# A change to a kernel

A Trainium2 kernel in raw Bass. Each change is traced through the code before it is run; then its result is given, and at the end why.

## The reference

~~~python
import numpy as np
import jax
import jax.numpy as jnp
def _softmax(x, axis=-1):
    return jax.nn.softmax(x, axis=axis)
def _gelu(x):
    return jax.nn.gelu(x, approximate=True)
def _silu(x):
    return jax.nn.silu(x)
def _sigmoid(x):
    return jax.nn.sigmoid(x)
def _layernorm(x, axis=-1, eps=1e-05):
    m = jnp.mean(x, axis=axis, keepdims=True)
    v = jnp.var(x, axis=axis, keepdims=True)
    return (x - m) / jnp.sqrt(v + eps)
def _scatter_add(tgt, idx, src, axis=0):
    return tgt.at[idx].add(src)
def _segment_sum(src, seg, n):
    return jax.ops.segment_sum(src, seg, n)
kernel_name = 'mk_prb_d1_jaxref_r8_d7edf2'
def setup_inputs(seed: int=0):
    np.random.seed(seed)
    _w = jnp.asarray
    def _L0_attn_setup():
        import jax, jax.numpy as jnp
        import numpy as np
        B, S, E, H = (2, 256, 256, 16)
        D = E // H
        NEG = -1e+30
        def alibi_slopes(n_heads):
            return jnp.asarray(2.0 ** (-8.0 * np.arange(1, n_heads + 1) / n_heads), dtype=jnp.float32)
        key = jax.random.key(seed)
        ks = jax.random.split(key, 5)
        sc = 0.02
        return {'x': jax.random.normal(ks[0], (B, S, E), dtype=jnp.float32), 'Wq': jax.random.normal(ks[1], (E, E), dtype=jnp.float32) * sc, 'Wk': jax.random.normal(ks[2], (E, E), dtype=jnp.float32) * sc, 'Wv': jax.random.normal(ks[3], (E, E), dtype=jnp.float32) * sc, 'Wo': jax.random.normal(ks[4], (E, E), dtype=jnp.float32) * sc, 'bo': jnp.zeros((E,), dtype=jnp.float32)}
    _L0_attn_in = _L0_attn_setup()
    def _L0_ffn_setup():
        import jax, jax.numpy as jnp
        import numpy as np
        TOP_K = 2
        key = jax.random.key(seed)
        ks = jax.random.split(key, 4)
        G, S, F, E, H = (4, 256, 256, 8, 256)
        return {'x': jax.random.normal(ks[0], (G, S, F), dtype=jnp.float32), 'router_logits': jax.random.normal(ks[1], (F, E), dtype=jnp.float32) * 0.02, 'gating_einsum': jax.random.normal(ks[2], (E, 2, H, F), dtype=jnp.float32) * 0.02, 'linear': jax.random.normal(ks[3], (E, H, F), dtype=jnp.float32) * 0.02, 'per_expert_scale': jnp.ones((E,), dtype=jnp.float32), 'router_scale': jnp.ones((F,), dtype=jnp.float32)}
    _L0_ffn_in = _L0_ffn_setup()
    _d = {'L0_attn_x': _L0_attn_in['x'], 'L0_attn_Wq': _L0_attn_in['Wq'], 'L0_attn_Wk': _L0_attn_in['Wk'], 'L0_attn_Wv': _L0_attn_in['Wv'], 'L0_attn_Wo': _L0_attn_in['Wo'], 'L0_attn_bo': _L0_attn_in['bo'], 'L0_ffn_router_logits': _L0_ffn_in['router_logits'], 'L0_ffn_gating_einsum': _L0_ffn_in['gating_einsum'], 'L0_ffn_linear': _L0_ffn_in['linear'], 'L0_ffn_per_expert_scale': _L0_ffn_in['per_expert_scale'], 'L0_ffn_router_scale': _L0_ffn_in['router_scale']}
    _x0 = _d['L0_attn_x']
    _d['L0_attn_x'] = jax.random.normal(jax.random.fold_in(jax.random.key(seed), 1), (4, 1024, 256), dtype=_x0.dtype)
    del _x0
    return _d
def reference(L0_attn_x, L0_attn_Wq, L0_attn_Wk, L0_attn_Wv, L0_attn_Wo, L0_attn_bo, L0_ffn_router_logits, L0_ffn_gating_einsum, L0_ffn_linear, L0_ffn_per_expert_scale, L0_ffn_router_scale):
    def _L0_attn_ref(x, Wq, Wk, Wv, Wo, bo):
        import jax, jax.numpy as jnp
        import numpy as np
        B, S, E, H = (2, 256, 256, 16)
        D = E // H
        NEG = -1e+30
        def alibi_slopes(n_heads):
            return jnp.asarray(2.0 ** (-8.0 * np.arange(1, n_heads + 1) / n_heads), dtype=jnp.float32)
        b, s, e = x.shape
        q = (x @ Wq).reshape(b, s, H, D).transpose(0, 2, 1, 3)
        k = (x @ Wk).reshape(b, s, H, D).transpose(0, 2, 1, 3)
        v = (x @ Wv).reshape(b, s, H, D).transpose(0, 2, 1, 3)
        scores = jnp.einsum('bhqd,bhkd->bhqk', q, k)
        i = jnp.arange(s)[:, None]
        j = jnp.arange(s)[None, :]
        causal = j <= i
        scores = jnp.where(causal[None, None], scores, NEG)
        bias = alibi_slopes(H)[:, None, None] * (j - i).astype(jnp.float32)
        scores = scores + bias[None]
        scores = scores / jnp.sqrt(jnp.float32(D))
        w = jax.nn.softmax(scores, axis=-1)
        ctx = jnp.einsum('bhqk,bhkd->bqhd', w, v).reshape(b, s, e)
        return ctx @ Wo + bo
    def _L0_ffn_ref(x, router_logits, gating_einsum, linear, per_expert_scale, router_scale):
        import jax, jax.numpy as jnp
        import numpy as np
        TOP_K = 2
        G, S, F = x.shape
        E = router_logits.shape[-1]
        H = linear.shape[1]
        k = TOP_K
        dtype = x.dtype
        var = jnp.mean(jnp.square(x.astype(jnp.float32)), axis=-1, keepdims=True)
        router_input = x * jax.lax.rsqrt(var + 1e-06).astype(dtype)
        root_size = jax.lax.rsqrt(jnp.array(F, dtype=dtype))
        router_input = router_input * root_size * router_scale.astype(dtype)
        logits = jnp.einsum('gsd,de->gse', router_input, router_logits.astype(dtype))
        logits32 = logits.astype(jnp.float32)
        probs = jax.nn.softmax(logits32, axis=-1)
        _, choices = jax.lax.approx_max_k(logits32, k=k)
        indicator = jax.nn.one_hot(choices, E, dtype=probs.dtype).sum(axis=-2)
        renorm = jnp.sum(indicator * probs, axis=-1, keepdims=True)
        renorm = jnp.where(renorm > 0.0, renorm, 1.0)
        weights = probs / renorm
        x_flat = x.reshape((-1, F))
        batch_size = G * S
        choices_flat = choices.ravel()
        xs_order = choices_flat.argsort()
        xs_reverse_argsort = xs_order.argsort()
        xs_indices = jnp.repeat(jnp.arange(batch_size), k)[xs_order]
        sorted_xs = x_flat[xs_indices, :]
        choices_oh = jax.nn.one_hot(choices, num_classes=E, dtype=jnp.int32)
        tokens_per_expert = jnp.sum(choices_oh, axis=(0, 1, 2))
        combine_weights = (choices_oh.astype(jnp.float32) * jnp.expand_dims(weights, axis=2)).sum(axis=-1).astype(weights.dtype)
        w_gate = jnp.transpose(gating_einsum, (0, 3, 1, 2)).reshape(E, F, 2 * H)
        gate_out = jax.lax.ragged_dot(sorted_xs, w_gate.astype(dtype), group_sizes=tokens_per_expert)
        gate_out = gate_out.reshape(gate_out.shape[0], 2, H)
        activation = jax.nn.gelu(gate_out[:, 0, :]) * gate_out[:, 1, :]
        expert_outputs = jax.lax.ragged_dot(activation, linear.astype(dtype), group_sizes=tokens_per_expert)
        expert_indices = jnp.repeat(jnp.arange(E), tokens_per_expert, total_repeat_length=expert_outputs.shape[0])
        expert_outputs = expert_outputs * per_expert_scale.astype(expert_outputs.dtype)[expert_indices, None]
        out = expert_outputs[xs_reverse_argsort].reshape((G, S, k, -1))
        out = jnp.einsum('blkd,blk->bld', out, combine_weights, preferred_element_type=out.dtype)
        return out
    x = L0_attn_x
    xn = _layernorm(x, axis=-1)
    x = x + _L0_attn_ref(xn, L0_attn_Wq, L0_attn_Wk, L0_attn_Wv, L0_attn_Wo, L0_attn_bo) + _L0_ffn_ref(xn, L0_ffn_router_logits, L0_ffn_gating_einsum, L0_ffn_linear, L0_ffn_per_expert_scale, L0_ffn_router_scale)
    return x
_drawn_inputs = setup_inputs
def setup_inputs(seed=0):
    import zlib
    import numpy as np
    out = dict(_drawn_inputs(seed))
    spreads = {'L0_attn_bo': (0.0, 0.1),
     'L0_ffn_per_expert_scale': (1.0, 0.6),
     'L0_ffn_router_scale': (1.0, 0.6)}
    factors = {'L0_attn_Wq': 8.0,
     'L0_attn_Wk': 8.0,
     'L0_attn_Wv': 3.573,
     'L0_attn_Wo': 3.581,
     'L0_ffn_router_logits': 5.078,
     'L0_ffn_gating_einsum': 4.379,
     'L0_ffn_linear': 4.382}
    for name, (base, spread) in spreads.items():
        noise = np.random.default_rng([zlib.crc32(name.encode()), seed]).standard_normal(out[name].shape)
        drawn = base * np.exp(spread * noise) if base else spread * noise
        out[name] = jnp.asarray(drawn.astype(out[name].dtype))
    for name, factor in factors.items():
        out[name] = (out[name] * factor).astype(out[name].dtype)
    return out
~~~

## The kernel

This version passes the check below. Parts that the changes do not touch are left out, as marked.

~~~python
from contextlib import ExitStack
import concourse.bass as bass
from concourse import mybir
import numpy as np
P = 128
F32 = mybir.dt.float32
BF16 = mybir.dt.bfloat16
I32 = mybir.dt.int32
U32 = mybir.dt.uint32
U16 = mybir.dt.uint16
ALU = mybir.AluOpType
ACT = mybir.ActivationFunctionType
AX_X = mybir.AxisListType.X
ds = bass.ds
B, S, D = 4, 1024, 256
NH, HD = 16, 16
TOK = B * S
NT = TOK // P
DH = D // P
NQ = NH // 4
NE, HID = 8, 256
CH = 512
NC = TOK // CH
NST = 2 * TOK // P + NE
LN_EPS, RMS_EPS = 1e-5, 1e-6
NEG = -1e30
KT = S // P
Q_PART = [0, 1, 2, 0, 1, 0]
K_PART = [0, 0, 0, 1, 1, 2]
R_ALIBI = 6 * HD
R_MAX = R_ALIBI + 6
ROWS = R_MAX + 3
VW = HD + 1
SCALE = float(HD) ** -0.5
UNITS = [
    [(0, 0, 0, 512)],
    [(0, 0, 512, 512)],
    [(0, 1, 128, 384), (384, 3, 384, 128)],
    [(0, 1, 512, 512)],
    [(0, 2, 256, 256), (256, 6, 768, 256)],
    [(0, 2, 512, 512)],
    [(0, 3, 512, 512)],
    [(0, 4, 512, 512)],
    [(0, 5, 640, 384), (384, 7, 896, 128)],
]
# ... lines 46 to 51 stand in the diff
LEAD = 12
SLOTS = 4 * NU
FIRST_PART = 24
def slot_items():
    ahead1 = [(1, k) for k in range(LEAD, NI)]
    ahead2 = [(2, k) for k in range(LEAD)]
    out, done = [], 0
    for s in range(SLOTS):
        if s < FIRST_PART:
            upto = (s + 1) * len(ahead1) // FIRST_PART
            out.append(ahead1[done:upto])
            done = upto
        else:
            n = s - FIRST_PART
            out.append(ahead2[n:n + 1])
    return out
SLOT_ITEMS = slot_items()
assert sum(map(len, SLOT_ITEMS)) == NI
def project(nc, ins, scratch, keep):
    with ExitStack() as ctx:
        sb = lambda name, shape, dt=F32: ctx.enter_context(nc.sbuf_tensor(name, shape, dt))
        ps = lambda name, shape: ctx.enter_context(nc.psum_tensor(name, shape, F32))
        sem = lambda name: ctx.enter_context(nc.semaphore(name))
        w_qk = sb("w_qk", [P, DH, NQ, P])
        w_vr = sb("w_vr", [P, DH, D + NE])
        rscale = sb("rscale", [P, DH])
        ident, mhalf = keep["ident"], keep["mhalf"]
        x_in = sb("x_in", [P, 2, 4, D])
        xn = sb("xn", [P, 2, 4, D])
        stats = sb("stats", [P, 2, 4, 6])
        mv = sb("mv", [P, 2, 4, 2])
        veps = sb("veps", [P, 2, 4])
        rstd = sb("rstd", [P, 2, 4])
        rsq = sb("rsq", [P, 2, 4])
        xT = sb("xT", [P, 2, DH, CH])
        rest = sb("rest", [P, 2, CH])
        parts = sb("parts", [P, NQ, 3, CH], BF16)
        vt = sb("vt", [P, 2, 4, NQ, 4, VW])
        unused = sb("unused", [P, NST, 2], I32)
        tpsum = ps("tpsum", [P, DH, CH])
        qkpsum = ps("qkpsum", [P, 2, CH])
        vpsum = ps("vpsum", [P, 2, CH])
        weights_in = sem("weights_in")
        unused_set = sem("unused_set")
        const_set = sem("const_set")
        rweight_set = sem("rweight_set")
        ones_set = sem("ones_set")
        passed = sem("passed1")
        x_loaded = [sem(f"x_loaded{i}") for i in range(2)]
        x_stored = [sem(f"x_stored{i}") for i in range(2)]
        parts_stored = [sem(f"parts_stored{i}") for i in range(NQ)]
        v_stored = [sem(f"v_stored{i}") for i in range(2)]
        map_stored = sem("map_stored")
        dve_step = sem("dve_step")
        pool_step = sem("pool_step")
        mv_ready = sem("mv_ready")
        rstd_ready = sem("rstd_ready")
        xn_ready = sem("xn_ready")
        tp_ready = sem("tp_ready")
        xT0_ready = sem("xT0_ready")
        xT1_ready = sem("xT1_ready")
        qk_ready = sem("qk_ready")
        p1_ready = sem("p1_ready")
# ... lines 115 to 120 left out
        RING = 2
        def chunks(eng, body):
            with eng.Fori(0, NC // 2 - 1) as i:
# ... lines 124 to 130 left out
        def _(sp):
# ... lines 132 to 141 left out
            def stores(c, par, load):
                sp.wait_ge(xn_ready, c + 1)
                sp.dma_start(xn_rows[ds(c, 1)].rearrange("a p t d -> (a p) t d"), xn[:, par]).then_inc(x_stored[par], 16)
                if load:
                    sp.dma_start(x_in[:, par], x_rows[ds(c + 2, 1)].rearrange("a p t d -> (a p) t d")).then_inc(x_loaded[par], 16)
                for q in range(NQ):
                    sp.wait_ge(p3_ready, 4 * c + q + 1 + RING)
                    sp.dma_start(scratch["qk"][q].rearrange("a p t -> p a t")[:, :, ds(CH * c, CH)],
                                 parts[:, q]).then_inc(parts_stored[q], 16)
                sp.wait_ge(v_taken, 4 * c + 4 + RING)
                for q in range(NQ):
                    sp.dma_start(scratch["v"][q].rearrange("(t p) w -> p t w", p=P)[:, ds(4 * c, 4), :],
                                 vt[:, par, :, q].rearrange("p t h w -> p t (h w)")).then_inc(v_stored[par], 16)
            with sp.Fori(0, NC // 2 - 1) as i:
# ... lines 156 to 168 left out
        def _(pool):
            pool.sem_inc(p3_ready, RING)
# ... lines 171 to 175 left out
            pool.memset(vt[:, :, :, :, :, :].rearrange("p b t q h w -> p (b t q h) w")[:, :, HD:VW], 1.0).then_inc(ones_set, 1)
            pool.wait_ge(const_set, 2)
            STEPS = 3
            def rstds(c, par):
# ... lines 180 to 188 left out
                pool.tensor_tensor(keep["msq"][:, ds(4 * c, 4)], rsq[:, par], mv[:, par, :, 1], ALU.mult).then_inc(pool_step, 1)
# ... lines 190 to 200 left out
        def _(dve):
            dve.sem_inc(rest_ready, RING)
            dve.wait_ge(weights_in, 64)
            for dh in range(DH):
                last = dve.tensor_scalar(w_vr[:, dh, D:D + NE], w_vr[:, dh, D:D + NE], rscale[:, dh:dh + 1], None, ALU.mult)
            last.then_inc(rweight_set, 1)
            def normalise(c, par, i):
                dve.wait_ge(x_loaded[par], 16 * (i + 1))
                for t in range(4):
                    last = dve.bn_stats(stats[:, par, t], x_in[:, par, t])
                last.then_inc(dve_step, 1)
                dve.wait_ge(dve_step, c + 1)
                dve.sem_inc(passed, 1)
                for t in range(4):
                    last = dve.bn_aggr(mv[:, par, t], stats[:, par, t])
                last.then_inc(mv_ready, 1)
# ... lines 217 to 219 left out
                for t in range(4):
                    last = dve.tensor_scalar(xn[:, par, t], x_in[:, par, t], mv[:, par, t, 0:1],
                                             rstd[:, par, t:t + 1], ALU.subtract, ALU.mult)
                last.then_inc(xn_ready, 1)
# ... lines 224 to 228 left out
            def body(c, par, nxt, i):
                if nxt:
                    normalise(c + 1, 1 - par, i + par)
                for q in range(NQ):
# ... lines 233 to 236 left out
                    dve.wait_ge(rest_ready, n + 1 + RING)
# ... lines 238 to 242 left out
        def _(act):
            act.sem_inc(v_taken, RING)
            def evacuate(c, par):
                act.wait_ge(tp_ready, 2 * c + 1)
                act.activation(xT[:, par, 0], tpsum[:, 0], ACT.Copy).then_inc(xT0_ready, 1)
            evacuate(0, 0)
            act.wait_ge(ones_set, 1)
            def body(c, par, nxt, i):
                for q in range(NQ):
# ... lines 252 to 254 left out
                    act.activation(parts[:, q, 0], qkpsum[:, q % 2], ACT.Copy).then_inc(p1_ready, 1)
# ... lines 256 to 258 left out
                for t in range(4):
                    act.wait_ge(v_ready, 4 * c + t + 1)
                    act.activation(vt[:, par, t].rearrange("p q h w -> p (q h) w")[:, :, 0:HD],
                                   vpsum[:, t % 2, 0:D].rearrange("p (g w) -> p g w", w=HD), ACT.Copy)
                    act.activation(keep["logits"][:, ds(4 * c + t, 1), :].rearrange("p a e -> p (a e)"),
                                   vpsum[:, t % 2, D:D + NE], ACT.Copy).then_inc(v_taken, 1)
            chunks(act, body)
        @block.tensor
        def _(pe):
            pe.wait_ge(const_set, 2)
            def transposes(c, par):
                pe.wait_ge(xn_ready, c + 1)
                for dh in range(DH):
                    for t in range(4):
                        last = pe.transpose(tpsum[:, dh, t * P:(t + 1) * P], xn[:, par, t, dh * P:(dh + 1) * P], ident[:, :])
                    last.then_inc(tp_ready, 1)
# ... lines 275 to 277 left out
            def body(c, par, nxt, i):
                pe.wait_ge(xT0_ready, c + 1)
                pe.wait_ge(xT1_ready, c + 1)
                for q in range(NQ):
                    pe.wait_ge(rest_ready, 4 * c + q + 1)
                    for dh in range(DH):
                        last = pe.matmul(qkpsum[:, q % 2], w_qk[:, dh, q], xT[:, par, dh], start=dh == 0, stop=dh == DH - 1)
                    last.then_inc(qk_ready, 1)
                if nxt:
                    transposes(c + 1, 1 - par)
                for t in range(4):
                    pe.wait_ge(v_taken, 4 * c + t + 1)
                    for dh in range(DH):
                        last = pe.matmul(vpsum[:, t % 2, 0:D + NE], xT[:, par, dh, t * P:(t + 1) * P], w_vr[:, dh],
                                         start=dh == 0, stop=dh == DH - 1)
                    last.then_inc(v_ready, 1)
            chunks(pe, body)
def route(nc, ins, scratch, keep):
    with ExitStack() as ctx:
        sb = lambda name, shape, dt=F32: ctx.enter_context(nc.sbuf_tensor(name, shape, dt))
        sem = lambda name: ctx.enter_context(nc.semaphore(name))
        counts = ctx.enter_context(nc.psum_tensor("counts", [P, 2, CH], F32))
# ... lines 300 to 338 left out
        def _(sp):
# ... lines 340 to 342 left out
        def _(pool):
            pool.tensor_scalar(msqe[:, :], keep["msq"][:, :], RMS_EPS, None, ALU.add).then_inc(pool_step, 1)
            pool.wait_ge(pool_step, 1)
            pool.tensor_tensor(rms[:, :], msqe[:, :], keep["mhalf"][:, 0:NT], ALU.pow).then_inc(rms_ready, 1)
# ... lines 347 to 355 left out
            for k in range(2):
                for c in range(2):
                    pool.iota(keep["entries"][:, k, :, c], pattern=[[P, NT]], base=k * c * TOK, channel_multiplier=1).then_inc(pool_set, 1)
            mask = keep["mask"]
# ... lines 360 to 364 left out
        def _(pe):
# ... lines 366 to 371 left out
        def _(act):
# ... lines 373 to 375 left out
        def _(dve):
# ... lines 377 to 385 left out
            then(dve.tensor_tensor(logit[:, :, :], keep["logits"][:, :, :], per_expert(rms[:, :]), ALU.mult))
# ... lines 387 to 413 left out
            for k in range(2):
# ... lines 415 to 417 left out
                then(dve.tensor_tensor(keep["weight"][:, k], sk[:, :], pk[k][:, :], ALU.mult))
# ... lines 419 to 433 left out
            for k in range(2):
                then(dve.tensor_tensor(picked[:, :, :], pos[:, :, :].rearrange("p e t -> p t e"), chosen[k][:, :, :], ALU.mult))
                then(dve.tensor_reduce(slot_f[:, :], picked[:, :, :], AX_X, ALU.add))
                then(dve.tensor_copy(keep["slot"][:, k], slot_f[:, :]))
            then(dve.tensor_tensor(past[:, :, :], tile_no[:, :, :], ends[0:1, :].rearrange("p (a e) -> p a e", a=1).to_broadcast([1, NST, NE]), ALU.is_ge))
            then(dve.tensor_reduce(tile_f[:, :], past[:, :, :], AX_X, ALU.add))
            dve.tensor_scalar(keep["tile_expert"][:, :], tile_f[:, :], float(NE - 1), None, ALU.min).then_inc(routed, 1)
            dve.wait_ge(routed, 1)
def attend(nc, ins, scratch, keep):
    with ExitStack() as ctx:
        sb = lambda name, shape, dt=F32: ctx.enter_context(nc.sbuf_tensor(name, shape, dt))
        sem = lambda name: ctx.enter_context(nc.semaphore(name))
        qs = [sb(f"qs{i}", [ROWS, 4, S], BF16) for i in range(NQ)]
        ks = [sb(f"ks{i}", [ROWS, 4, S], BF16) for i in range(NQ)]
        vs = [sb(f"vs{i}", [P, KT, 4, VW]) for i in range(NQ)]
        probs = sb("probs", [P, PRING, 4, CH])
# ... lines 450 to 455 left out
        mpsum = ctx.enter_context(nc.psum_tensor("mpsum", [P, 2, S], F32))
        spsum = ctx.enter_context(nc.psum_tensor("spsum", [P, 2, CH], F32))
        cpsum = ctx.enter_context(nc.psum_tensor("cpsum", [P, 2, CH], F32))
        stack_in = [sem(f"stack_in{i}") for i in range(NQ)]
        const_in = sem("const_in")
        v_in = [sem(f"v_in{i}") for i in range(NQ)]
# ... lines 462 to 469 left out
        exp_done = sem("exp_done")
        masked = sem("masked")
        pv_done = sem("pv_done")
        ctx_taken = sem("ctx_taken")
# ... lines 474 to 476 left out
        RING = 2
# ... lines 478 to 481 left out
        def steps(eng, body):
            with eng.Fori(0, B - 1) as b:
                for hq in range(NQ):
                    body(NQ * b + hq, b, hq, lambda j: True)
            for hq in range(NQ):
                body(NQ * (B - 1) + hq, B - 1, hq, lambda j, hq=hq: hq + j < NQ)
# ... lines 488 to 490 left out
        def _(sp):
# ... lines 492 to 494 left out
            def load(b, hq):
                parts_of = scratch["qk"][hq]
                for r in range(len(Q_PART)):
                    for side, dst, part in ((0, qs[hq], Q_PART[r]), (1, ks[hq], K_PART[r])):
                        src = parts_of[part, 4 * HD * side:4 * HD * (side + 1), ds(S * b, S)]
                        sp.dma_start(dst[HD * r:HD * (r + 1), :, :], src.rearrange("(h d) t -> d h t", d=HD)).then_inc(stack_in[hq], 16)
                sp.dma_start(vs[hq][:, :, :, :].rearrange("p t h w -> p t (h w)"),
                             scratch["v"][hq][ds(S * b, S), :].rearrange("(t p) w -> p t w", p=P)).then_inc(v_in[hq], 16)
# ... lines 503 to 506 left out
            def tile_entries(t, par):
                sp.dma_start(entries[:, par], keep["entries"][:, :, ds(2 * t, 2), :]).then_inc(entries_in[par], 16)
                sp.dma_start(slots[:, par], keep["slot"][:, :, ds(2 * t, 2)]).then_inc(entries_in[par], 16)
# ... lines 510 to 514 left out
            def body(t, b, hq, has):
                par = hq % 2
                if has(3):
                    sp.wait_ge(pv_done, PRING + NU * t)
# ... lines 519 to 525 left out
            for i in range(2):
                sp.wait_ge(entries_out[i], 64 * (B * NQ // 2))
        @block.gpsimd
        def _(pool):
# ... lines 530 to 540 left out
            def mask_unit(n, u):
                if not DIAG[u]:
                    return
                wait_apart(pool, exp_done, 4 * n + 4 + RING)
                for c in DIAG[u]:
                    part = probs[:, u % PRING, :, c:c + P]
# ... lines 547 to 551 left out
        def _(dve):
            dve.sem_inc(m_taken, RING)
            dve.memset(cpsum[:, :, :], 0.0).then_inc(cleared, 1)
            def item(t, hq, k):
                n = NI * t + k
                slot = (NI * hq + k) % RING
                dve.wait_ge(m_taken, n + 1)
                wait_apart(dve, m_ready, n + 1)
                if k < NI - 1:
                    h, qt = ITEMS[k]
                    w = (qt + 1) * P
                    last = dve.tensor_tensor_reduce(junk[:, slot, 0:w], mpsum[:, slot, 0:w], keep["mask"][:, S - w:S], 1.0, 3 * NEG,
                                                    ALU.add, ALU.max, maxima[:, hq % 2, h, qt:qt + 1])
                    last.then_inc(m_taken, 1)
# ... lines 566 to 571 left out
                dve.wait_ge(m_taken, n + 1 + RING)
                dve.tensor_copy(parts[:, 1], mrest[:, :]).then_inc(max_step, 1)
                dve.wait_ge(max_step, 3 * t + 2)
                dve.tensor_tensor(parts[:, 2], mrest[:, :], parts[:, 1], ALU.subtract).then_inc(max_step, 1)
                dve.wait_ge(max_step, 3 * t + 3)
                dve.sem_inc(max_split, 1)
            for k in range(NI):
                item(0, 0, k)
            for k in range(LEAD):
                item(1, 1, k)
            def body(t, b, hq, has):
                for slot in SLOT_ITEMS:
                    for j, k in slot:
                        if has(j):
                            item(t + j, (hq + j) % NQ, k)
            steps(dve, body)
        @block.scalar
        def _(act):
            act.sem_inc(exp_done, RING)
            def exps(n, u, heads):
                for h in heads:
                    m = 4 * n + h
                    act.wait_ge(s_ready, m + 1)
                    if h == 0:
                        act.wait_ge(pv_done, n + 1)
                    act.activation(probs[:, u % PRING, h], spsum[:, h % 2], ACT.Exp, scale=SCALE).then_inc(exp_done, 1)
            exps(0, 0, range(4))
            def body(t, b, hq, has):
                for u in range(1, NU):
                    exps(NU * t + u, u, range(4))
                if has(1):
                    exps(NU * t + NU, 0, range(4))
                act.wait_ge(pv_done, NU * t + NU + PRING)
                act.activation(keep["ctxT"][:, ds(t, 1), 0:CH].rearrange("p a c -> p (a c)"), cpsum[:, 0], ACT.Copy)
                act.activation(keep["ctxT"][:, ds(t, 1), CH:S].rearrange("p a c -> p (a c)"), cpsum[:, 1], ACT.Copy).then_inc(ctx_taken, 1)
            steps(act, body)
        @block.tensor
        def _(pe):
            pe.sem_inc(pv_done, PRING)
            pe.sem_inc(ctx_taken, 1)
            pe.wait_ge(cleared, 1)
            pe.wait_ge(const_in, 16 * 2 * NQ)
            def item(t, b, hq, k):
                n = NI * t + k
                slot = (NI * hq + k) % RING
                if k == 0:
                    pe.wait_ge(stack_in[hq], 16 * STACK_DMAS * (b + 1))
                pe.wait_ge(m_taken, n + 1)
                if k < NI - 1:
                    h, qt = ITEMS[k]
                    w = (qt + 1) * P
                    for c in range(0, w, CH):
                        e = min(w, c + CH)
                        last = pe.matmul(mpsum[:, slot, c:e], qs[hq][0:R_MAX, h, qt * P:(qt + 1) * P], ks[hq][0:R_MAX, h, c:e],
                                         start=True, stop=True)
                    last.then_inc(m_ready, 1)
                else:
                    pe.wait_ge(m_taken, n + RING)
                    pe.transpose(mpsum[0:4 * KT, slot, 0:P], maxima[:, hq % 2].rearrange("p h q -> p (h q)"), keep["ident"][:, :]).then_inc(m_ready, 1)
            def scores(n, hq, u, h):
                m = 4 * n + h
                pe.wait_ge(exp_done, m + 1)
                for c, kt, q0, w in UNITS[u]:
# ... lines 635 to 653 stand in the diff
            for k in range(LEAD):
                item(1, 0, 1, k)
                if k % 3 == 0:
                    scores(0, 0, 0, k // 3)
            def body(t, b, hq, has):
                for j in range(1, NU + 1):
                    u, n = j % NU, NU * t + j
                    b1, hq1 = quad(b, hq, 1) if j == NU else (b, hq)
                    for h in range(4):
                        if j < NU or has(1):
                            if u == 0 and h == 0:
                                pe.wait_ge(mrow_in[hq1], 48 * (b1 + 1))
                            scores(n, hq1, u, h)
# ... lines 667 to 673 stand in the diff
    AHEAD = 6
    with ExitStack() as ctx:
        sb = lambda name, shape, dt=F32: ctx.enter_context(nc.sbuf_tensor(name, shape, dt))
        sem = lambda name: ctx.enter_context(nc.semaphore(name))
        w_gu = sb("w_gu", [P, NE * DH, 2 * HID])
        w_down = sb("w_down", [P, NE * DH, D])
        rows = sb("rows", [P, RR, D])
        from_row = sb("from_row", [P, RR, 2], I32)
        to_row = sb("to_row", [P, RR, 2], I32)
        xT = sb("xTs", [P, 2, DH, P])
        gate = sb("gate", [P, 2, HID])
        hid = sb("hid", [P, 2, HID])
        hT = sb("hT", [P, 2, DH, P])
        y = sb("y", [P, 2, D])
        tp = ctx.enter_context(nc.psum_tensor("tp", [P, 2, CH], F32))
        gu = ctx.enter_context(nc.psum_tensor("gu", [P, 2, CH], F32))
        hp = ctx.enter_context(nc.psum_tensor("hp", [P, 2, CH], F32))
        yp = ctx.enter_context(nc.psum_tensor("yp", [P, 2, CH], F32))
        w_in = sem("w_in")
        from_in = [sem(f"from_in{i}") for i in range(RR)]
        to_in = [sem(f"to_in{i}") for i in range(RR)]
        rows_in = [sem(f"rows_in{i}") for i in range(RR)]
        y_out = [sem(f"y_out{i}") for i in range(RR)]
        y_free, passed = sem("y_free"), sem("passed4")
        tp_ready, xT_ready = sem("tps_ready"), sem("xTs_ready")
        gu_ready, gate_ready, hid_ready = sem("gu_ready"), sem("gate_ready"), sem("hid_ready")
        hp_ready, hT_ready = sem("hp_ready"), sem("hT_ready")
        yp_ready, y_ready = sem("yp_ready"), sem("y_ready")
        block = ctx.enter_context(nc.Block())
        slot_map = scratch["map"].rearrange("(s p) c -> s p c", p=P)
        def tiles(eng, body):
            with eng.Fori(0, NST // 2) as i:
                for par in range(2):
                    body(2 * i + par, par, i)
        @block.sync
        def _(sp):
            for e in range(NE):
                sp.dma_start(w_gu[:, e * DH:(e + 1) * DH], ins["w_gu"][:, e * DH:(e + 1) * DH]).then_inc(w_in, 16)
                sp.dma_start(w_down[:, e * DH:(e + 1) * DH], ins["w_down"][:, e * DH:(e + 1) * DH]).then_inc(w_in, 16)
            sp.sem_inc(tp_ready, RR)
            sp.sem_inc(y_free, RR)
            def from_rows(s, m):
                sp.wait_ge(tp_ready, s + 1)
                sp.dma_start(from_row[:, m], slot_map[ds(s, 1)].rearrange("a p c -> (a p) c")).then_inc(from_in[m], 16)
            def to_rows(s, m):
                sp.wait_ge(y_free, s + 1)
                sp.dma_start(to_row[:, m], slot_map[ds(s, 1)].rearrange("a p c -> (a p) c")).then_inc(to_in[m], 16)
            for m in range(RR):
                from_rows(m, m)
            with sp.Fori(0, NST // RR - 1) as i:
                for m in range(RR):
                    from_rows(RR * (i + 1) + m, m)
                    to_rows(RR * i + m, m)
            for m in range(RR):
                to_rows(NST - RR + m, m)
        @block.gpsimd
        def _(pool):
            def gather(s, m, i):
                pool.wait_ge(from_in[m], 16 * (i + 1))
                pool.sem_inc(passed, 1)
                pool.indirect_dma_start(rows[:, m], None, scratch["xn"],
                                        bass.IndirectOffsetOnAxis(ap=from_row[:, m, 0:1].bitcast(U32), axis=0)).then_inc(rows_in[m], 16)
# ... lines 736 to 748 left out
            with pool.Fori(0, turns) as i:
# ... lines 750 to 759 left out
        def _(act):
            def xT_copy(s, par):
                act.wait_ge(tp_ready, s + 1 + RR)
                act.activation(xT[:, par].rearrange("p a t -> p (a t)"), tp[:, par, 0:D], ACT.Copy).then_inc(xT_ready, 1)
# ... lines 764 to 766 left out
            def store(s, par):
                act.wait_ge(yp_ready, s + 1)
                act.wait_ge(y_free, s + 1 + RR - 2)
                act.activation(y[:, par], yp[:, par, 0:D], ACT.Copy).then_inc(y_ready, 1)
# ... lines 771 to 775 left out
            with act.Fori(0, NST // 2 - 2) as i:
# ... lines 777 to 786 left out
                store(s, s % 2)
        @block.vector
        def _(dve):
            def body(s, par, i):
                dve.wait_ge(gate_ready, s + 1)
                dve.tensor_tensor(hid[:, par], gu[:, par, HID:2 * HID], gate[:, par], ALU.mult).then_inc(hid_ready, 1)
                dve.wait_ge(hp_ready, s + 1)
                dve.tensor_copy(hT[:, par].rearrange("p a t -> p (a t)"), hp[:, par, 0:HID]).then_inc(hT_ready, 1)
            tiles(dve, body)
        @block.tensor
        def _(pe):
            pe.wait_ge(w_in, 16 * 2 * NE)
            def rows_T(s, m, i):
                pe.wait_ge(rows_in[m], 16 * (i + 1))
                for dh in range(DH):
                    last = pe.transpose(tp[:, m % 2, dh * P:(dh + 1) * P], rows[:, m, dh * P:(dh + 1) * P], keep["ident"][:, :])
                last.then_inc(tp_ready, 1)
            def gate_up(s, par):
                e = pe.value_load(keep["tile_expert"][0:1, ds(s, 1)], min_val=0, max_val=NE - 1)
                pe.wait_ge(xT_ready, s + 1)
                for dh in range(DH):
                    last = pe.matmul(gu[:, par], xT[:, par, dh], w_gu[:, ds(e * DH + dh, 1)].rearrange("p a c -> p (a c)"),
                                     start=dh == 0, stop=dh == DH - 1)
                last.then_inc(gu_ready, 1)
            def hidden_T(s, par):
                pe.wait_ge(hid_ready, s + 1)
                for dh in range(DH):
                    last = pe.transpose(hp[:, par, dh * P:(dh + 1) * P], hid[:, par, dh * P:(dh + 1) * P], keep["ident"][:, :])
                last.then_inc(hp_ready, 1)
            def down(s, par):
                e = pe.value_load(keep["tile_expert"][0:1, ds(s, 1)], min_val=0, max_val=NE - 1)
                pe.wait_ge(hT_ready, s + 1)
                for dh in range(DH):
                    last = pe.matmul(yp[:, par, 0:D], hT[:, par, dh], w_down[:, ds(e * DH + dh, 1)].rearrange("p a c -> p (a c)"),
                                     start=dh == 0, stop=dh == DH - 1)
                last.then_inc(yp_ready, 1)
            rows_T(0, 0, 0)
            gate_up(0, 0)
            rows_T(1, 1, 0)
            gate_up(1, 1)
            hidden_T(0, 0)
            rows_T(2, 2, 0)
            with pe.Fori(0, NST // RR - 1) as i:
                for j in range(2, 2 + RR):
                    s, par = RR * i + j, j % 2
                    gate_up(s, par)
                    hidden_T(s - 1, 1 - par)
                    rows_T(s + 1, (j + 1) % RR, i + (j + 1) // RR)
                    down(s - 2, par)
            gate_up(NST - 2, 0)
            hidden_T(NST - 3, 1)
            rows_T(NST - 1, RR - 1, NST // RR - 1)
            down(NST - 4, 0)
            gate_up(NST - 1, 1)
            hidden_T(NST - 2, 0)
            down(NST - 3, 1)
            hidden_T(NST - 1, 1)
            down(NST - 2, 0)
            pe.wait_ge(y_ready, NST - 2)
            down(NST - 1, 1)
def combine(nc, ins, scratch, keep, out):
    with ExitStack() as ctx:
# ... lines 849 to 855 stand in the diff
        xr = sb("xr", [P, PB, 2, D])
        wts = sb("wts", [P, PB, 2, 2])
        inv = sb("inv", [P, 2, NH])
        ctxn = sb("ctxn", [P, 2, NH, HD])
        ctxnT = sb("ctxnT", [P, 2, 2, D])
        yk = sb("yk", [P, PB, 2, 2, D])
        xb = sb("xb", [P, 2, 2, D])
        acc = sb("acc", [P, 3, 2, D])
        done = sb("done", [P, 2, 2, D])
        sumsT = ctx.enter_context(nc.psum_tensor("sumsT", [P, 2, CH], F32))
        backT = ctx.enter_context(nc.psum_tensor("backT", [P, 2, CH], F32))
        proj = ctx.enter_context(nc.psum_tensor("proj", [P, 2, CH], F32))
        w_in = sem("wo_in")
# ... lines 869 to 874 stand in the diff
        x_rows = ins["x"].rearrange("(g p) d -> p g d", p=P)
        y_rows = [scratch["y"][k * TOK:(k + 1) * TOK].rearrange("(g p) d -> p g d", p=P) for k in range(2)]
        out_rows = out.rearrange("(g p) d -> p g d", p=P)
        RING = 2
        def pairs(eng, body):
            with eng.Fori(0, B - 1) as b:
                for p in range(1, PB + 1):
                    body(b, p)
            for p in range(1, PB + 1):
                body(B - 1, p)
        def exists(b, p):
            return not isinstance(b, int) or PB * b + p < NP
        @block.sync
        def _(sp):
            sp.dma_start(w_o[:, :, :], ins["w_o"]).then_inc(w_in, 16)
            sp.dma_start(bias[:, :], ins["bo"].partition_broadcast(P)).then_inc(w_in, 16)
            for i in range(2):
# ... lines 892 to 898 stand in the diff
                sp.dma_start(wts[:, p], keep["weight"][:, :, ds(g, 2)]).then_inc(loaded[p], 16)
            def store(b, p):
                sp.wait_ge(pair_done, PB * b + p + 1 + RING)
                sp.dma_start(out_rows[:, ds(2 * (PB * b + p), 2), :], done[:, p % 2]).then_inc(out_done[p % 2], 16)
            for p in range(PB):
                load(0, p)
            with sp.Fori(0, B - 1) as b:
                for p in range(PB):
                    store(b, p)
                    load(b + 1, p)
            for p in range(PB):
                store(B - 1, p)
            for i in range(2):
                sp.wait_ge(out_done[i], 16 + 16 * (NP // 2))
        @block.gpsimd
        def _(pool):
            pool.wait_ge(w_in, 32)
            with pool.Fori(0, B) as b:
                for p in range(PB):
                    pool.wait_ge(loaded[p], 16 * LOADS * (b + 1))
                    pool.wait_ge(pair_done, PB * b + p + 1)
                    pool.tensor_tensor(xb[:, p % 2], xr[:, p], bias[:, :].rearrange("p (a d) -> p a d", a=1).to_broadcast([P, 2, D]), ALU.add).then_inc(xb_ready, 1)
        @block.tensor
        def _(pe):
            pe.sem_inc(norm_ready, 1)
# ... lines 924 to 930 stand in the diff
                        last = pe.transpose(sumsT[:, t, P * q:P * (q + 1)], sums[:, p, q, P * t:P * (t + 1)], keep["ident"][:, :])
                last.then_inc(sumsT_ready, 1)
            def turn_back(b, p):
                p, b = p % PB, b + p // PB
                pe.wait_ge(norm_ready, PB * b + p + 2)
                for t in range(2):
                    for dh in range(DH):
                        last = pe.transpose(backT[:, p % 2, D * t + P * dh:D * t + P * (dh + 1)],
                                            ctxn[:, t].rearrange("p h w -> p (h w)")[:, P * dh:P * (dh + 1)], keep["ident"][:, :])
                last.then_inc(backT_ready, 1)
            def project_pair(b, p):
                p, b = p % PB, b + p // PB
                pe.wait_ge(ctxnT_ready, PB * b + p + 1)
                for t in range(2):
                    for dh in range(DH):
                        last = pe.matmul(proj[:, p % 2, D * t:D * (t + 1)], ctxnT[:, p % 2, t, P * dh:P * (dh + 1)], w_o[:, dh],
                                         start=dh == 0, stop=dh == DH - 1)
                last.then_inc(proj_ready, 1)
            turn(0, 0)
            turn_back(0, 0)
            turn(0, 1)
            def body(b, p):
                if exists(b, p):
                    turn_back(b, p)
                    if exists(b, p + 1):
                        turn(b, p + 1)
                project_pair(b, p - 1)
# ... lines 958 to 968 stand in the diff
            dve.wait_ge(w_in, 32)
            def normalise(b, p):
                p, b = p % PB, b + p // PB
                n = PB * b + p
                dve.wait_ge(sumsT_ready, n + 1)
                heads = sumsT[:, :, :].rearrange("p t (h w) -> p t h w", w=32)
                for t in range(2):
                    dve.reciprocal(inv[:, t], heads[:, t, :, HD]).then_inc(inv_ready, 1)
                if not isinstance(b, int) or n > 0:
                    dve.wait_ge(backT_ready, n)
                dve.wait_ge(inv_ready, 2 * n + 2)
                for t in range(2):
                    last = dve.tensor_tensor(ctxn[:, t], heads[:, t, :, 0:HD],
                                             inv[:, t].rearrange("p (h a) -> p h a", a=1).to_broadcast([P, NH, HD]), ALU.mult)
                last.then_inc(norm_ready, 1)
            def total_up(b, p):
                p, b = p % PB, b + p // PB
                n = PB * b + p
                dve.wait_ge(proj_ready, n + 1)
                dve.wait_ge(xb_ready, n + 1)
                dve.tensor_tensor(acc[:, 0].rearrange("p t d -> p (t d)"), proj[:, p % 2], xb[:, p % 2].rearrange("p t d -> p (t d)"), ALU.add).then_inc(acc_ready, 1)
                dve.wait_ge(acc_ready, n + 1)
                dve.wait_ge(loaded[p], 16 * LOADS * (b + 1))
                for t in range(2):
                    dve.scalar_tensor_tensor(acc[:, 1, t], yk[:, p, 0, t], wts[:, p, 0, t:t + 1], acc[:, 0, t], ALU.mult, ALU.add).then_inc(one_ready, 1)
                dve.wait_ge(out_done[p % 2], 16 * (PB // 2 * b + p // 2 + 1))
                for t in range(2):
                    dve.wait_ge(one_ready, 2 * n + t + 1)
                    last = dve.scalar_tensor_tensor(done[:, p % 2, t], yk[:, p, 1, t], wts[:, p, 1, t:t + 1], acc[:, 1, t], ALU.mult, ALU.add)
                last.then_inc(pair_done, 1)
            normalise(0, 0)
            normalise(0, 1)
            def body(b, p):
                if exists(b, p + 1):
                    normalise(b, p + 1)
                total_up(b, p - 1)
            pairs(dve, body)
def build(nc, ins, out):
    with ExitStack() as ctx:
        sb = lambda name, shape, dt=F32: ctx.enter_context(nc.sbuf_tensor(name, shape, dt))
        keep = {
            "ident": sb("ident", [P, P]),
            "mhalf": sb("mhalf", [P, NT]),
            "mask": sb("mask", [P, S]),
            "msq": sb("msq", [P, NT]),
            "logits": sb("logits", [P, NT, NE]),
            "weight": sb("weight", [P, 2, NT]),
            "slot": sb("slot", [P, 2, NT], I32),
            "entries": sb("entries", [P, 2, NT, 2], I32),
            "tile_expert": sb("tile_expert", [1, NST], I32),
            "ctxT": sb("ctxT", [P, B * NQ, S]),
        }
        scratch = {
            "xn": nc.dram_tensor("xn_rows", [TOK, D], F32).ap(),
            "qk": nc.dram_tensor("qk_parts", [NQ, 3, P, TOK], BF16).ap(),
            "v": nc.dram_tensor("v_rows", [NQ, TOK, 4 * VW], F32).ap(),
            "map": nc.dram_tensor("slot_map", [NST * P, 2], I32).ap(),
            "y": nc.dram_tensor("expert_rows", [2 * TOK + NST * P, D], F32).ap(),
        }
        project(nc, ins, scratch, keep)
        route(nc, ins, scratch, keep)
        attend(nc, ins, scratch, keep)
        experts(nc, ins, scratch, keep)
        combine(nc, ins, scratch, keep, out)
# ... lines 1033 to 1035 left out
def constants():
    slopes = (2.0 ** (-8.0 * np.arange(1, NH + 1) / NH)).astype(np.float32)
    parts, rest = [], slopes.copy()
    for _ in range(3):
# ... lines 1040 to 1050 left out
def kernel(L0_attn_x, L0_attn_Wq, L0_attn_Wk, L0_attn_Wv, L0_attn_Wo, L0_attn_bo, L0_ffn_router_logits,
# ... lines 1052 to 1082 left out
    return r.results[0]["out"].reshape(B, S, D)
~~~

## The check

Each version is built for the chip and then run in the instruction-level simulator with its race detector on. The run must end, and the outputs must be finite and agree with the reference within bounds. A version can fail by a data race, a semaphore race, a deadlock, NaN or inf, wrong values, a read of memory that it has not written, or a refusal by the build. The simulator fills memory that was never written with NaN and refuses most reads of bytes that still belong to an earlier tile.

## Change 1, to the kernel above

~~~diff
--- before.py
+++ after.py
@@ -46,6 +46,13 @@
 NU = len(UNITS)
 DIAG = [[c for c, kt, q0, _ in u if q0 == kt * P] for u in UNITS]
 MASKED = [sum(map(len, DIAG[:u])) for u in range(NU + 1)]
+def pv_halves(unit):
+    diagonal = [(c, kt, q0, P) for c, kt, q0, _ in unit if q0 == kt * P]
+    if diagonal:
+        return [(c + P, kt, q0 + P, w - P) for c, kt, q0, w in unit if w > P], diagonal
+    (c, kt, q0, w), = unit
+    return [(c, kt, q0, w // 2)], [(c + w // 2, kt, q0 + w // 2, w // 2)]
+PV = [pv_halves(u) for u in UNITS]
 PRING = 3
 ITEMS = [(h, qt) for h in range(4) for qt in (7, 0, 6, 1, 5, 2, 4, 3)]
 NI = len(ITEMS) + 1
@@ -635,19 +642,21 @@
                     last = pe.matmul(spsum[:, h % 2, c:c + w], ks[hq][:, h, kt * P:(kt + 1) * P], qs[hq][:, h, q0:q0 + w],
                                      start=True, stop=True)
                 last.then_inc(s_ready, 1)
-            def weighted(n, t, b, hq, u):
-                pe.wait_ge(exp_done, 4 * n + 4 + RING)
-                if DIAG[u]:
+            def weighted(n, t, b, hq, u, half):
+                if half == 0:
+                    pe.wait_ge(exp_done, 4 * n + 4 + RING)
+                    if u == 0:
+                        pe.wait_ge(v_in[hq], 16 * (b + 1))
+                        pe.wait_ge(ctx_taken, t + 1)
+                elif DIAG[u]:
                     pe.wait_ge(masked, MASKED[NU] * t + MASKED[u + 1])
-                if u == 0:
-                    pe.wait_ge(v_in[hq], 16 * (b + 1))
-                    pe.wait_ge(ctx_taken, t + 1)
-                for c, kt, q0, w in UNITS[u]:
-                    half = q0 // CH
+                for c, kt, q0, w in PV[u][half]:
+                    bank = q0 // CH
                     for h in range(4):
-                        last = pe.matmul(cpsum[32 * h:32 * h + VW, half, q0 - half * CH:q0 - half * CH + w], vs[hq][:, kt, h], probs[:, u % PRING, h, c:c + w],
-                                         start=kt == 0, stop=kt == (3 if half == 0 else 7), tile_position=(0, 32 * h), skip_group_check=True)
-                last.then_inc(pv_done, 1)
+                        last = pe.matmul(cpsum[32 * h:32 * h + VW, bank, q0 - bank * CH:q0 - bank * CH + w], vs[hq][:, kt, h], probs[:, u % PRING, h, c:c + w],
+                                         start=kt == 0 and half == 0, stop=kt == (3 if bank == 0 else 7), tile_position=(0, 32 * h), skip_group_check=True)
+                if half == 1:
+                    last.then_inc(pv_done, 1)
             for k in range(NI):
                 item(0, 0, 0, k)
             pe.wait_ge(mrow_in[0], 48)
@@ -667,7 +676,8 @@
                         for ahead, k in SLOT_ITEMS[4 * (j - 1) + h]:
                             if has(ahead):
                                 item(t + ahead, *quad(b, hq, ahead), k)
-                    weighted(n - 1, t, b, hq, j - 1)
+                        if h % 2 == 1:
+                            weighted(n - 1, t, b, hq, j - 1, h // 2)
             steps(pe, body)
 def experts(nc, ins, scratch, keep):
     RR = 4
@@ -849,7 +859,7 @@
         sb = lambda name, shape, dt=F32: ctx.enter_context(nc.sbuf_tensor(name, shape, dt))
         sem = lambda name: ctx.enter_context(nc.semaphore(name))
         NP, PB = NT // 2, KT // 2
-        LOADS = 5
+        LOADS = 4
         w_o = sb("w_o", [P, DH, D])
         bias = sb("bias", [P, D])
         sums = sb("sums", [P, PB, NQ, 2 * P])
@@ -869,6 +879,7 @@
         loaded = [sem(f"loaded{i}") for i in range(PB)]
         out_done = [sem(f"out_done{i}") for i in range(2)]
         sumsT_ready, inv_ready, norm_ready = sem("sumsT_ready"), sem("inv_ready"), sem("norm_ready")
+        staged = sem("staged")
         backT_ready, ctxnT_ready, proj_ready = sem("backT_ready"), sem("ctxnT_ready"), sem("proj_ready")
         xb_ready, acc_ready, one_ready, pair_done = sem("xb_ready"), sem("acc_ready"), sem("one_ready"), sem("pair_done")
         block = ctx.enter_context(nc.Block())
@@ -892,7 +903,6 @@
                 sp.sem_inc(out_done[i], 16)
             def load(b, p):
                 g = 2 * (PB * b + p)
-                sp.dma_start(sums[:, p], keep["ctxT"][:, ds(NQ * b, NQ), 2 * P * p:2 * P * (p + 1)]).then_inc(loaded[p], 16)
                 sp.dma_start(xr[:, p], x_rows[:, ds(g, 2), :]).then_inc(loaded[p], 16)
                 for k in range(2):
                     sp.dma_start(yk[:, p, k], y_rows[k][:, ds(g, 2), :]).then_inc(loaded[p], 16)
@@ -924,7 +934,7 @@
             pe.wait_ge(w_in, 32)
             def turn(b, p):
                 p, b = p % PB, b + p // PB
-                pe.wait_ge(loaded[p], 16 * LOADS * (b + 1))
+                pe.wait_ge(staged, PB * b + p + 1)
                 pe.wait_ge(norm_ready, PB * b + p + 1)
                 for t in range(2):
                     for q in range(NQ):
@@ -958,11 +968,22 @@
             pairs(pe, body)
         @block.scalar
         def _(act):
-            with act.Fori(0, B) as b:
-                for p in range(PB):
+            def stage(b, p):
+                p, b = p % PB, b + p // PB
+                act.activation(sums[:, p], keep["ctxT"][:, ds(NQ * b, NQ), 2 * P * p:2 * P * (p + 1)], ACT.Copy).then_inc(staged, 1)
+            stage(0, 0)
+            stage(0, 1)
+            def turned(b, p):
                     act.wait_ge(backT_ready, PB * b + p + 1)
                     act.wait_ge(pair_done, PB * b + p + 1)
                     act.activation(ctxnT[:, p % 2].rearrange("p t c -> p (t c)"), backT[:, p % 2], ACT.Copy).then_inc(ctxnT_ready, 1)
+                    if exists(b, p + 2):
+                        stage(b, p + 2)
+            with act.Fori(0, B - 1) as b:
+                for p in range(PB):
+                    turned(b, p)
+            for p in range(PB):
+                turned(B - 1, p)
         @block.vector
         def _(dve):
             dve.sem_inc(pair_done, RING)
~~~

### Trace

1. The diff, hunk by hunk.
   - `pv_halves`/`PV`: splits each unit's (column, kt, q0, w) list into two halves.
   - `weighted(..., half)`: the waits on `exp_done`, `v_in`, `ctx_taken`, `masked` are divided by half; the matmul into `cpsum` gets `start=kt == 0 and half == 0`; `pv_done` rises only on half 1.
   - The body calls `weighted` after h=1 and h=3.
   - `LOADS` goes 5 to 4; semaphore `staged` is added; the SP copy of `keep["ctxT"]` into `sums` is removed; `turn` waits on `staged`.
   - ScalarE gains `stage`, which fills `sums`, and `turned`, with a peeled last trip.

2. `PV` by hand.
   - Units 0: (0,0,0,512), q0 = 0 = kt*P, so half 0 = (128,0,128,384), half 1 = (0,0,0,128).
   - Unit 1: (0,0,512,512), no diagonal; halves (0,0,512,256) and (256,0,768,256).
   - Unit 2: half 0 = (128,1,256,256), since (384,3,384,128) has w = P; half 1 = (0,1,128,128),(384,3,384,128).
   - Unit 3: (0,1,512,512), split 256/256.
   - Unit 4: half 0 = (128,2,384,128),(384,6,896,128); half 1 = (0,2,256,128),(256,6,768,128).
   - Units 5, 6: 256/256. Unit 7: (0,4,512,512) is diagonal, since 4*128 = 512: half 0 = (128,4,640,384), half 1 = (0,4,512,128).
   - Unit 8: half 0 = (128,5,768,256), half 1 = (0,5,640,128),(384,7,896,128).
   - Every half is non-empty, so `last` is bound. Single-tuple unpacking serves units 1, 3, 5, 6, each with one entry. Coverage equals the old columns.

3. Do the start flags keep the accumulation right? Unit 0 half 0 has start=True on bank 0 columns 128–511; half 1 has start=False on columns 0–127. The Trainium skill's PSUM page says a `first_mm` matmul clears the bits of the whole 2 KiB bank on the quadrants it writes, so columns 0–127 have clear bits after half 0 and the half 1 matmul overwrites. Heads h sit at 32h, separate quadrants, each started by its own matmul. VW = 17 partitions rounds to one quadrant.
   Unit 1 half 0 starts bank 1 columns 0–255; half 1 with start False overwrites columns 256–511. If half 1 had kept start=True it would clear the bits of the first part, which would then lose its sum; the flag avoids this. Later units accumulate with kt ≥ 1. Unit 2's kt=1 on 128–511 finds bits set. In the next step t, the bits are all cleared again at unit 0 and unit 1. Columns in bank 0 from 0–127 receive only kt=0, written in half 1: stale bits are cleared in half 0 by then. Good.
   `stop` appears early in bank 0, with kt=3 in unit 2 before unit 4's kt=2, and in bank 1 with kt=7 in unit 8, as formerly. `skip_group_check=True` stands. A read of pending data is gated by `pv_done`, not by stop.

4. Does the simulator object to start=False where memory was not written? `dve.memset(cpsum[:, :, :], 0.0)` with `pe.wait_ge(cleared, 1)` covers all of it.

5. Are the waits of each half enough? Half 0 of diagonal units excludes the diagonal columns c..c+P. GpSimd's `part = probs[:, u % PRING, :, c:c + P]` masks only these columns after `exp_done`. Half 0 reads the other columns after the same `exp_done` wait, so it overlaps the masking on disjoint bytes. Entry ranges: unit 2, mask columns 0–127 and 384–511; half 0 reads 128–383. Unit 4: masks 0–127, 256–383; half 0 reads 128–255 and 384–511. Unit 8: masks 0–127 and 384–511, half 0 reads 128–383. Disjoint. Half 1 of a diagonal unit waits `masked`; half 1 of a non-diagonal unit follows half 0's `exp_done` wait on the same queue.
   Matmul reads of `probs` finish before `pv_done` since the skill says MATMULs complete in program order; ScalarE's rewrite waits `pv_done` ≥ n+1 with preload 3, meaning unit n-3 done. Unchanged.

6. Does the earlier placement deadlock? In the old order, `weighted(n-1)` ran after four `scores(n,...)`. Now half 0 runs after h=0,1. It waits `exp_done` for 4(n-1)+4+2, all four exps of unit n-1. Those need `s_ready` 4(n-1)+4, issued in the previous trip. They need `pv_done` ≥ n (h==0 only; unit n-1's first exp), with preload 3, meaning units through n-4: done. `scores(n, h)` waits `exp_done` ≥ m+1, for m=4n+2: exp 4n+0 done, which waits `pv_done` ≥ n+1, i.e. unit n-3 done. PE finished unit n-2 in the previous trip. No cycle.
   `masked` waits `exp_done`, plus what stands ahead of it in GpSimd's queue: GpSimd's own work and its `entries_in` wait, whose loads SP issues two steps ahead. `ctx_taken` ≥ t+1 in half 0 of u=0 (n-1 = 9t, j=1) comes after scores(9t+1, 0..1) rather than 0..3. ScalarE's copy of step t-1 follows exps(9t, 0..3) and `pv_done` ≥ 9t+3, with 9t+3 meaning unit 9t-1 done, which PE issued in j=9 of the prior trip. exps(9t) need s_ready for 9t, also earlier. Closed.
   Guard at j=9 without has(1): `scores` is skipped, `weighted` still runs for h=1 and 3. Correct. `item` slots: `pe` may wait `m_taken`, DVE independent of PV. `mrow_in` at h=0 of j=9 depends on maxima items, done ahead of it as before: SP there waits `pv_done` ≥ PRING + NU*t under has(3), which is earlier than the present trip.

7. cpsum reading by ScalarE for `ctxT` versus PE: half 0 of u=0 writes bank 0 after `ctx_taken`. Half 1 of u=0 and unit 1 follow. Closed.

8. `wait_apart` for masking: `wait_apart(pool, exp_done, 4 * n + 4 + RING)` is unseen but unchanged, and PE's own `exp_done` wait has the same value it had.

9. `combine`: who fills `sums`? ScalarE copies `ctxT[:, 4b..4b+3, 256p..256p+255]`, shape [P,4,256], into `sums[:, p]` [P,NQ,256]. Shapes agree; `ctxT` is written by `attend` on ScalarE before that block's end. SBUF to SBUF Copy with three dims is legal. Does it carry NaN from unwritten rows? `cpsum` was zeroed on all 128 partitions, and ctxT copies all of them, so the rows are finite.
   PE wait: `staged` ≥ 4b+p+1 with PB = KT//2 = 4. Stages go 0,1,2,... in one order. Count: stage n increments once, total 16.

10. Buffer reuse: stage n+2 writes `sums[(n+2)%4]`, last read by turn n-2. `turned` n waits `backT_ready` ≥ n+1, raised by turn_back(n), which PE issues after turn(n), so turn(n-2) is complete. Ordered. Is the wait chained directly to ScalarE? `act.wait_ge(backT_ready, ...)` comes before stage, on the same queue. Good.
    Does PE get staged in time? PE order: turn 0, turn_back 0, turn 1, then turn_back(1), turn(2), project(0)... turn(2) needs stage(2), issued after turned(0): needs backT_ready 1 and `pair_done` ≥ 1 with preload 2. Fine. turn(n+1) in body needs stage(n+1), issued after turned(n-1), which waits `backT_ready` n (issued before) and `pair_done` ≥ n, i.e. pair n-3 totalled; project(n-3) is issued before. No cycle.

11. Indices in `stage` within the loop: b is a loop value, p=3 gives `exists(b, 5)` true as b is not int; stage p=1,b+1. `p // PB` with p=5 gives 1. b max 2 in Fori(0, B-1), by `normalise`'s convention and the old `Fori(0, B)` over four b's, the end is exclusive, so b runs 0..2 and b+1 ≤ 3. Against `project`: `Fori(0, NC // 2 - 1)` plus tail agrees. Last: b=3, exists(3,p+2): 12+p+2<16 only for p=0,1, giving stages 14, 15. Total 2+12+2 = 16.

12. `LOADS` = 4: xr 1, yk 2, wts 1. GpSimd and DVE waits use 16*4*(b+1). SP reloads slot p after `store(b,p)` waits `pair_done`, which follows all reads of xr, yk, wts. Was there a subtle ordering through `loaded` for `sums`? PE no longer waits on it and reads only `sums`, `ident`. `w_in` wait remains. A transpose of `sums` next to `ident`: same dtypes as before.

13. Race over semaphores: `staged` has only ScalarE as incrementer. `pv_done` has one incrementer, preloaded by PE. In the tail, no waits are lost.

14. Forecast. The riskiest new access is unit 0/1 half 1 written without start; the bank-wide clear by half 0's `first_mm` closes it. The second is half 0 reading `probs` beside GpSimd masking, closed by disjoint columns. Nothing open was found, so a pass is expected, with remaining doubt in the race detector's granularity.

Verdict before the run: it passes the check (chance of passing: 85 in 100).

### Result

The version passed the check.

## Why change 1 passed

A near version gave wrong values:

~~~text
output 0 (4, 1024, 256): relative error 1.785e-01 (under 2e-2 is asked for); farthest at (0, 128, 0): 7.230175495147705 for 0.5910232067108154
~~~

From that version to this one:

~~~diff
--- before.py
+++ after.py
@@ -655,5 +655,5 @@
                     for h in range(4):
                         last = pe.matmul(cpsum[32 * h:32 * h + VW, bank, q0 - bank * CH:q0 - bank * CH + w], vs[hq][:, kt, h], probs[:, u % PRING, h, c:c + w],
-                                         start=kt == 0, stop=kt == (3 if bank == 0 else 7), tile_position=(0, 32 * h), skip_group_check=True)
+                                         start=kt == 0 and half == 0, stop=kt == (3 if bank == 0 else 7), tile_position=(0, 32 * h), skip_group_check=True)
                 if half == 1:
                     last.then_inc(pv_done, 1)
~~~

The easiest place to break is the accumulation in `cpsum` now that a kt = 0 unit is two matmuls per head into one bank. The line that keeps it right is `start=kt == 0 and half == 0`. The rule comes from the Trainium skill's PSUM page: a matmul with `first_mm` clears the written-bits, not the data, over the whole 2 KiB bank on the quadrants it writes. Each head has its own quadrant (`32 * h`, 17 partitions). Half 0 therefore clears the bank for that head, and half 1, without start, overwrites its own columns because their bits are clear.

The near version had `start=kt == 0`. In unit 0, half 1 (queries 0–127) then cleared the bits of queries 128–511, so unit 2's kt = 1 matmuls overwrote their kt = 0 sums. In unit 1, half 1 did the same to queries 512–767, which unit 3's half 0 overwrote. The message fits: its farthest element is at query 128, which by this rule keeps only key 128 of its 129 causal keys. The two versions differ in that one expression.

The early half reads no column that GpSimd masks: `pv_halves` puts each diagonal block in half 1, which waits on `masked`.

The trace in hindsight. The forecast was right. Step 3 decided it: it derived the bank-wide clear, the overwrite by half 1, and the loss that a start on both halves would cause, which is what the near version's run shows. Steps 2 and 5 recount correctly: the `PV` lists cover the old columns, and half 0 stays off the masked ones.

Step 12 is false where it says PE "reads only `sums`, `ident`". In `combine` PE also reads `ctxn`, `ctxnT` and `w_o`; those have their own waits on `norm_ready`, `ctxnT_ready` and `w_in`, so the conclusion stands.

Step 8 rested on the left-out body of `wait_apart`, and step 6's `mrow_in` argument on left-out SP lines. Step 14's doubt about the race detector's granularity is settled for the simulator by the pass; a chip run is not run.

To carry over. When one accumulating PSUM matmul is split into column pieces of the same bank and quadrant, and each piece is still to be accumulated onto after the others are issued, check that only the first piece issued carries start, since a later start clears the written-bits of the pieces before it and their next accumulation overwrites them.
